# A change to a kernel

A Trainium2 kernel in raw Bass. Each change is traced through the code before it is run; then its result is given, and at the end why.

## The inputs

From the reference program:

~~~python
kernel_name = 'mk_gps_d1_gnn_r8_a6d8d4'
~~~

The reference program's inputs, by name, type and shape:

~~~text
x: float32 [6250, 256]
src: int32 [200000]
dst: int32 [200000]
L0_gnn_W: float32 [256, 256]
L0_gnn_b: float32 [256]
L0_gnn_prelu_a: float32 [256]
L0_mix_W_qkv: float32 [256, 384]
L0_mix_W_out: float32 [128, 256]
L0_mix_b_out: float32 [256]
L0_ffn_Wg: float32 [256, 8]
L0_ffn_bg: float32 [8]
L0_ffn_bias: float32 [8]
L0_ffn_W1: float32 [8, 256, 512]
L0_ffn_b1: float32 [8, 512]
L0_ffn_W2: float32 [8, 512, 256]
L0_ffn_b2: float32 [8, 256]
~~~

## The kernel

This version passes the check below. Parts that the changes do not touch are left out, as marked.

~~~python
from contextlib import ExitStack
import concourse.bass as bass
from concourse import mybir
F32 = mybir.dt.float32
BF16 = mybir.dt.bfloat16
I32 = mybir.dt.int32
U32 = mybir.dt.uint32
ALU = mybir.AluOpType
ACT = mybir.ActivationFunctionType
AX_X = mybir.AxisListType.X
P = 128
NODES, D = 6250, 256
EDGES = 200000
KC = D // P
HEADS, HEAD = 4, 32
HID = HEADS * HEAD
EXPERTS, EXPERT_DIM = 8, 512
FC = EXPERT_DIM // P
EPS = 1e-5
BLOCKS = -(-NODES // P)
LAST_ROWS = NODES - (BLOCKS - 1) * P
# ... lines 22 to 32 left out
PARTS = 3
# ... lines 34 to 37 left out
PER_GROUP = 2
ALL_GROUPS = TILES // GROUP
SLICE = 7
# ... lines 41 to 44 left out
SECTIONS = ALL_GROUPS // SLICE // SECTION
# ... lines 46 to 48 left out
BEFORE_COUNT = 18
AFTER_COUNT = 3
SPLIT = BEFORE_COUNT + 2 * SECTIONS + AFTER_COUNT
PER_SEVENTH = (BLOCKS - SPLIT) // 7
QUAD = 4
QUADS = (BLOCKS - 1) // QUAD
OFF_GRID = 1.0e6
def gps_layer(nc, x, src, dst, w_gnn, b_gnn, prelu_a, w_qkv, w_out, b_out, w_gate, b_gate, gate_bias,
              w1, b1, w2, b2, out, table, xnt):
    assert EDGES <= TILES * P and GROUPS == 4 and BLOCKS % 2 == 1
    with ExitStack() as ctx:
        def sb(name, shape, dt=F32):
            return ctx.enter_context(nc.sbuf_tensor(name, shape, dt))
        def sem(name):
            return ctx.enter_context(nc.semaphore(name))
        def wait(eng, semaphore, value):
            if isinstance(value, int) and value <= 0:
                return
            eng.wait_ge(semaphore, value)
        s_passed = {name: sem(f"s_passed_{name}") for name in ("act", "dve", "pool", "pe")}
        def passed(eng, name):
            eng.sem_inc(s_passed[name], 1)
# ... lines 71 to 119 left out
        x_all = acc_region[:, 0:BLOCKS * D].rearrange("p (b d) -> p b d", d=D)
# ... lines 121 to 127 left out
        assert 4 * D + SEVENTH * PARTS * D // 2 <= kv_at
        gathered = g_region[:, :].rearrange("p (t d) -> p t d", d=PARTS * D)
        base_bc = w_region[:, 2 * D:2 * D + COLS // GROUP]
        def words(at, n, dt=F32):
            return g_region[:, 2 * at:2 * (at + n)].bitcast(dt)
# ... lines 133 to 145 left out
        assert slot + COLS <= g_words - COLS
# ... lines 147 to 155 left out
        assert SECTIONS * STACK * REACH <= 2 * COLS and SECTIONS * REACH <= 512
# ... lines 157 to 159 left out
        group_at = GROUP * PARTS * D // 2
        hot_g = words(group_at, 2 * GROUP * P // 2).bitcast(BF16).rearrange("p (r t n) -> p r t n", r=2, t=GROUP)
        iota_n = words(group_at + GROUP * P, P)
        shifted = words(group_at + GROUP * P + P, 4 * GROUP)
        xt_buf = x_ld[:, :, :].rearrange("p r (k n) -> p r k n", k=KC)
        wgnn_sb = x2_t[:, :, :, :].rearrange("p r k n -> p r (k n)")
        hid_flat = hid_t[:, :, :, :].rearrange("p r f n -> p (r f n)")
        stat6 = hid_flat[:, 0:6 * BLOCKS].rearrange("p (b s) -> p b s", s=6)
        ln = hid_flat[:, 6 * BLOCKS:14 * BLOCKS].rearrange("p (r b) -> p r b", r=8)
        b1_rows = agg_t[0:EXPERTS * FC, 0, :]
        rows = xt_ld[:, :, :, :].rearrange("p r k n -> p (r k n)")[0:1, :]
        rows2 = h_ld[:, :, :, :].rearrange("p r k n -> p (r k n)").bitcast(F32)[0:1, 0:D + 2 * EXPERTS]
        exp_t = [acc[:, :, :].rearrange("p r d -> p (r d)"), hid_flat[:, 0:QUAD * P]]
        exp_n = [x2_t[:, :, :, :].rearrange("p r k n -> p (r k n)"), hid_flat[:, QUAD * P:2 * QUAD * P]]
        kmax7 = gate[:, 0, :]
        ctx_m, ctx_mt = tmp[:, 0:P], tmp[:, P:2 * P]
        ctx_w = xn2[:, :]
# ... lines 177 to 183 stand in the diff
        s_ident = sem("s_ident")
        s_const = sem("s_const")
        s_rawf = sem("s_rawf")
        s_turned = sem("s_turned")
        s_src = sem("s_src")
        s_dst = sem("s_dst")
        s_cast = sem("s_cast")
        s_base = sem("s_base")
        s_basebc = sem("s_basebc")
        s_var = sem("s_var")
        s_std = sem("s_std")
        s_ln = sem("s_ln")
        s_bn = sem("s_bn")
        s_bc = sem("s_bc")
        s_slice = sem("s_slice")
        s_counted = sem("s_counted")
        s_bccopied = sem("s_bccopied")
        s_deg = sem("s_deg")
        s_zeros = sem("s_zeros")
        s_xn = sem("s_xn")
        s_tr = sem("s_tr")
        s_xt = sem("s_xt")
# ... lines 206 to 216 stand in the diff
                body(0, 0)
                body(1, 1)
                lo = 2
            fours = (hi - lo) // 4
            if fours > 1:
                with eng.Fori(0, fours) as four:
                    for n in range(4):
                        body(four * 4 + (lo + n), (lo + n) % 2)
                lo += 4 * fours
            for b in range(lo, hi):
                body(b, b % 2)
        def row(ap):
# ... lines 229 to 235 stand in the diff
                act.activation(xn_buf[:, r, :], row(x_all[:, bass.ds(b, 1), :]), ACT.Identity,
                               scale=ln[:, 5, bass.ds(b, 1)], bias=ln[:, 6, bass.ds(b, 1)]).then_inc(s_xn, 1)
# ... lines 238 to 250 stand in the diff
                act.copy(row(x_all[:, bass.ds(b, 1), :]), ps_hv[r][:, 0:D])
                act.copy(kv_all[:, bass.ds(b, 1), :, :].rearrange("p a r n -> p (a r n)"),
                         ps_hv[r][:, D:2 * D]).then_inc(s_kept, 1)
            def body(b, r):
# ... lines 255 to 264 stand in the diff
                wait(pe, s_kept, b - 1)
                for k in range(KC):
                    pe.matmul(ps_hv[r][:, 0:D], xt_buf[:, r, k, :], wgnn_sb[:, k, :],
                              start=(k == 0), stop=(k == KC - 1))
                for k in range(KC):
                    pe.matmul(ps_hv[r][:, D:D + P], xt_buf[:, r, k, :], wqkv_sb[:, k, 2 * HID:3 * HID],
                              start=(k == 0), stop=(k == KC - 1))
                for k in range(KC):
                    last = pe.matmul(ps_hv[r][:, D + P:D + 2 * P], wqkv_sb[:, k, HID:2 * HID],
                                     xt_buf[:, r, k, :], start=(k == 0), stop=(k == KC - 1))
                last.then_inc(s_hv, 1)
            def body(b, r):
                pe.wait_ge(s_xn, b + 1)
                wait(pe, s_xt, b - 1)
                for k in range(KC):
                    last = pe.transpose(ps_tr[r][:, k * P:(k + 1) * P], xn_buf[:, r, k * P:(k + 1) * P], ident[:])
                last.then_inc(s_tr, 1)
# ... lines 282 to 287 stand in the diff
                whole = (CHUNKS - 1) * P * P
                rest = FULL_TILES - (CHUNKS - 1) * P
                sp.wait_ge(s_pad, 3)
                for n, edges in ((1, dst), (0, src)):
                    raw = raw_i[:, n * COLS:(n + 1) * COLS].rearrange("t (c e) -> t c e", e=P)
                    sp.dma_start(raw[:, 0:CHUNKS - 1, :],
                                 edges[0:whole].rearrange("(c t e) -> t c e", t=P, e=P)).then_inc(s_edges[n], 16)
                    sp.dma_start(raw[0:rest, CHUNKS - 1, :],
# ... lines 296 to 308 stand in the diff
                sp.dma_start(b2_f, b2).then_inc(s_wb, 16)
                for to, bias in ((rows[:, 0:D], b_gnn), (rows[:, D:2 * D], prelu_a), (rows2[:, 0:D], b_out),
                                 (rows2[:, D:D + EXPERTS], b_gate),
                                 (rows2[:, D + EXPERTS:D + 2 * EXPERTS], gate_bias)):
                    sp.dma_start(to, bias.rearrange("(a n) -> a n", a=1)).then_inc(s_wb, 16)
                sp.wait_ge(s_split, 5)
                for i in range(PARTS):
                    for j in range(PARTS):
                        at = (i * PARTS + j) * EXPERTS
                        sp.dma_start(b2_parts[at:at + EXPERTS, :], b2_split[:, j, :]).then_inc(s_wb, 16)
                sp.wait_ge(s_wb, (9 + PAIRS_OF_PARTS) * 16)
            @block.gpsimd
            def _(pool):
                last = (CHUNKS - 1) * P
                pool.memset(raw_i[:, last:COLS], 0).then_inc(s_pad, 1)
                pool.memset(raw_i[:, COLS + last:2 * COLS], -1).then_inc(s_pad, 1)
                pool.memset(x_all[:, BLOCKS - 1, :], 0.0).then_inc(s_pad, 1)
                pool.memset(eps_sb[:], EPS).then_inc(s_const, 1)
                pool.memset(ones[:], 1.0).then_inc(s_const, 1)
                pool.memset(ident[:], 0.0).then_inc(s_ident, 1)
                pool.wait_ge(s_ident, 1)
                pool.affine_select(out=ident[:], in_=ident[:], compare_op=ALU.not_equal, fill=1.0, base=0,
                                   pattern=[[-1, P]], channel_multiplier=1).then_inc(s_ident, 1)
                pool.iota(iota_w[:], [[1, WINDOW]], base=0, channel_multiplier=0,
                          allow_small_or_imprecise_dtypes=True).then_inc(s_const, 1)
                pool.memset(small[0:1, 256:258], 0.0).then_inc(s_const, 1)
                pool.iota(ramp, [[PER_GROUP, COLS // GROUP], [0, GROUP]], base=-PER_GROUP, channel_multiplier=0,
# ... lines 336 to 341 stand in the diff
                for n in (1, 0):
                    pe.wait_ge(s_rawf, 2 - n)
                    for c in range(CHUNKS):
                        last = pe.transpose(psum[4 * n + c // 4][:, c % 4 * P:(c % 4 + 1) * P],
                                            raw_f[:, n * COLS + c * P:n * COLS + (c + 1) * P], ident[:])
                    last.then_inc(s_turned, 1)
                pe.wait_ge(s_src, 1)
                pe.wait_ge(s_dst, 1)
                pe.wait_ge(s_w, 2 * 16)
                body, products = project_pe(pe)
                over_blocks(pe, body, 0, 6)
                pe.wait_ge(s_base, 1)
                pe.wait_ge(s_const, 6)
                pe.matmul(psum[7][:, 0:COLS // GROUP], ones[0:1, :], small[0:1, 0:COLS // GROUP],
                          start=True, stop=True).then_inc(s_basebc, 1)
                over_blocks(pe, body, 6, 8)
                pe.wait_ge(s_wb, 9 * 16)
                pe.matmul(psum[5][:, 0:2 * D], ones[0:1, :], rows, start=True, stop=True)
# ... lines 360 to 366 left out
                over_blocks(pe, body, 8, BEFORE_COUNT)
# ... lines 368 to 374 left out
                def slice_(section, i, r):
                    pe.wait_ge(s_slice, section * SECTION + (i + 1))
                    area = ps_count[:, bass.ds(section * HALF_BANK, STACK * REACH)].rearrange(
                        "p (t c) -> p t c", t=STACK)
                    for g in range(SLICE):
                        at = (i * SLICE + g) * PER_GROUP
                        for t in range(g * GROUP, (g + 1) * GROUP, STACK):
                            last = pe.matmul(area[:, :, at:at + HI],
# ... lines 383 to 387 left out
                with pe.Fori(0, SECTIONS) as section:
                    for i in range(SECTION):
                        slice_(section, i, i % 2)
                        if i % 2 == 1:
                            body(section * 2 + (BEFORE_COUNT + i // 2), i // 2)
                zeros(False).then_inc(s_counted, 1)
                over_blocks(pe, body, SPLIT - AFTER_COUNT, SPLIT)
                pe.wait_ge(s_deg, 1)
                for h in range(P // LO):
                    pe.matmul(psum[5][:, 0:BLOCKS], select[:, h, :],
                              deg_lo[:, PER_GROUP:PER_GROUP + DEG_COLS].rearrange(
                                  "p (b h) -> p b h", h=P // LO)[:, :, h],
                              start=(h == 0), stop=(h == P // LO - 1))
                pe.matmul(psum[6][:, 0:1], ones[0:STACK * LO, :], flag[0:STACK * LO, 0:1], start=True, stop=True)
                pe.matmul(psum[6][:, 1:2], ones[0:1, :], flag[0:1, 2:3], start=True, stop=True)
                pe.matmul(psum[6][:, 2:3], ones[:], flag[:, 3:4], start=True, stop=True).then_inc(s_deg, 1)
            @block.scalar
            def _(act):
                act.wait_ge(s_turned, 2)
                for b in range(4):
                    m = min(512, COLS - 512 * b)
# ... lines 409 to 415 stand in the diff
                    act.activation(ln[:, 4, lo:hi], ln[:, 3, lo:hi], ACT.Sqrt, bias=eps_sb[:, 0:1]).then_inc(s_std, 1)
                roots(0)
                act.wait_ge(s_ln, 1)
                over_blocks(act, body, 0, 2)
                roots(1)
                over_blocks(act, body, 2, 4)
                act.wait_ge(s_ln, 2)
                over_blocks(act, body, 4, 8)
                for n in range(2, 6):
                    roots(n)
                act.wait_ge(s_basebc, 1)
                act.copy(base_bc, psum[7][:, 0:COLS // GROUP]).then_inc(s_bccopied, 1)
                act.wait_ge(s_bc, 1)
                act.copy(bgnn_bc[:], psum[5][:, 0:D])
                act.copy(prelu_bc[:], psum[5][:, D:2 * D])
                act.copy(bout_bc[:], psum[6][:, 0:D])
                act.copy(b1_t[:], psum[6][:, D:D + EXPERTS * FC])
                act.copy(gate_bc[:], psum[6][:, 3 * P:3 * P + EXPERTS]).then_inc(s_bccopied, 1)
                act.wait_ge(s_ln, 6)
                over_blocks(act, body, 8, SPLIT)
            @block.vector
            def _(dve):
                chain = [0]
                def link(ins):
                    chain[0] += 1
                    ins.then_inc(s_bn, 1)
# ... lines 442 to 454 stand in the diff
                    chain[0] += hi - lo
                    dve.wait_ge(s_bn, chain[0])
                    st = lambda m: stat6[:, lo:hi, m]
                    to = lambda m: ln[:, m, lo:hi]
                    link(dve.tensor_tensor(to(0), st(1), st(4), ALU.add))
                    link(dve.tensor_scalar(to(0), to(0), 0.5, None, ALU.mult))
                    link(dve.tensor_tensor(to(1), st(1), st(4), ALU.subtract))
                    link(dve.tensor_scalar(to(1), to(1), 0.5, None, ALU.mult))
                    link(dve.tensor_tensor(to(1), to(1), to(1), ALU.mult))
                    link(dve.tensor_tensor(to(2), st(2), st(5), ALU.add))
                    dve.scalar_tensor_tensor(out=to(3), in0=to(2), scalar=1.0 / D, in1=to(1),
                                             op0=ALU.mult, op1=ALU.add).then_inc(s_var, 1)
                def norms(n):
                    lo, hi = X_LOADS[n]
                    dve.wait_ge(s_std, n + 1)
                    link(dve.reciprocal(ln[:, 5, lo:hi], ln[:, 4, lo:hi]))
                    dve.scalar_tensor_tensor(out=ln[:, 6, lo:hi], in0=ln[:, 0, lo:hi], scalar=-1.0,
                                             in1=ln[:, 5, lo:hi], op0=ALU.mult, op1=ALU.mult).then_inc(s_ln, 1)
                dve.memset(hid_zero, 0.0).then_inc(s_zeros, 1)
                dve.wait_ge(s_const, 6)
                for n in (1, 0):
                    dve.wait_ge(s_edges[n], 3 * 16)
                    dve.tensor_copy(raw_f[:, n * COLS:(n + 1) * COLS],
                                    raw_i[:, n * COLS:(n + 1) * COLS]).then_inc(s_rawf, 1)
                variances(0)
                dve.wait_ge(s_turned, 1)
                for b in range(4):
                    m = min(512, COLS - 512 * b)
                    last = dve.tensor_copy(dst_t[:, 512 * b:512 * b + m], psum[4 + b][:, 0:m])
                last.then_inc(s_dst, 1)
                norms(0)
                variances(1)
                dve.wait_ge(s_dst, 1)
                first = small.bitcast(I32)[0:1, 0:COLS // GROUP]
                link(dve.tensor_copy(first, dst_t[0:1, :].rearrange("p (g t) -> p g t", t=GROUP)[:, :, 0]))
                link(dve.tensor_scalar(base[:], first, -LO, None, ALU.bitwise_and))
                dve.tensor_copy(small[0:1, 0:COLS // GROUP], base[:]).then_inc(s_base, 1)
# ... lines 492 to 504 stand in the diff
                    for digit, hot, width in ((digit_lo, hot_lo, LO), (digit_hi, hot_hi, HI)):
                        tiles = digit[:, bass.ds(n * (SLICE * GROUP), SLICE * GROUP)]
                        last = dve.tensor_tensor(
                            hot[:, r, :, :],
                            iota_w[:, 0:width].unsqueeze(1).to_broadcast([P, SLICE * GROUP, width]),
                            tiles.unsqueeze(2).to_broadcast([P, SLICE * GROUP, width]), ALU.is_equal)
                    last.then_inc(s_slice, 1)
                for r in range(2):
                    slice_(r, r, True)
                dve.wait_ge(s_bccopied, 1)
                groups = "p (g t) -> p g t"
                link(dve.tensor_tensor(rel[:].rearrange(groups, t=GROUP), dst_t.rearrange(groups, t=GROUP),
                                       base_bc.unsqueeze(2).to_broadcast(
                                           [P, COLS // GROUP, GROUP]), ALU.subtract))
                span = small[:, 480:488]
                dve.tensor_reduce(span[:, 0:1], rel[:, 0:FULL_TILES], AX_X, ALU.min)
                link(dve.tensor_reduce(span[:, 1:2], rel[:, 0:FULL_TILES], AX_X, ALU.max))
# ... lines 522 to 537 left out
                def part(ins):
# ... lines 539 to 541 left out
                part(dve.tensor_copy(b2_split[:, 0, :], b2_f))
                part(dve.tensor_tensor(b2_rest, b2_f, b2_split[:, 0, :], ALU.subtract))
                part(dve.tensor_copy(b2_split[:, 1, :], b2_rest))
                part(dve.tensor_tensor(b2_rest, b2_rest, b2_split[:, 1, :], ALU.subtract))
                part(dve.tensor_copy(b2_split[:, 2, :], b2_rest))
# ... lines 547 to 549 left out
                with dve.Fori(1, ALL_GROUPS // SLICE // 2) as pair:
# ... lines 551 to 582 left out
        with nc.Block() as block:
# ... lines 584 to 588 left out
            def _(dve):
                dve.wait_ge(r_iota, 1)
                with dve.If(dve.value_load(flag_i[0:1, 0:1], min_val=0, max_val=1) > 0):
                    dve.tensor_scalar(rel[:], rel[:], OFF_GRID, None, ALU.subtract)
                    with dve.Fori(0, ALL_GROUPS) as g:
                        as_i = lambda n: shifted[:, n * GROUP:(n + 1) * GROUP].bitcast(I32)
                        dve.tensor_copy(as_i(0), dst_t[:, bass.ds(g * GROUP, GROUP)]).then_inc(r_digit, 1)
# ... lines 596 to 608 left out
            def _(pe):
                with pe.If(pe.value_load(flag_i[0:1, 0:1], min_val=0, max_val=1) > 0):
                    pe.matmul(hist[:, 0:BLOCKS], hid_zero[:, 0:P], hid_zero[:, 0:BLOCKS], start=True, stop=False,
                              skip_group_check=True)
                    with pe.Fori(0, ALL_GROUPS) as g:
# ... lines 614 to 627 left out
        def over_sevenths(eng, body):
            for n in range(SEVENTH):
                body(0, n, n, n % 2)
            with eng.Fori(0, (7 - 1) // 2) as pair:
                for half in range(2):
                    for n in range(SEVENTH):
                        c = pair * 2 + (1 + half)
                        body(c, n, c * SEVENTH + n, (1 + half + n) % 2)
        with nc.Block() as block:
            @block.vector
            def _(dve):
# ... lines 639 to 643 left out
                def body(c, n, b, r):
                    if n == 0 and at_least(c, 1):
                        dve.tensor_reduce(kmax7[:, bass.ds(c - 1, 1)],
                                          kv_all[:, bass.ds((c - 1) * SEVENTH, SEVENTH), 1, :],
                                          mybir.AxisListType.XY, ALU.max)
                    dve.wait_ge(s_hi, b + 1)
                    wait(dve, s_low, b - (SEVENTH - 1))
                    dve.scalar_tensor_tensor(out=rest_buf[:, n, :], in0=row(x_all[:, bass.ds(b, 1), :]),
                                             scalar=dinv[:, bass.ds(b, 1)], in1=parts[:, n, 0, :],
                                             op0=ALU.mult, op1=ALU.subtract).then_inc(s_rest, 1)
                    if n > 0:
                        second_part(n - 1, b - 1)
                    if n == SEVENTH - 1:
                        second_part(n, b)
                over_sevenths(dve, body)
                last = BLOCKS - 1
                dve.tensor_reduce(kmax7[:, 6:7], kv_all[:, last - SEVENTH + 1:last, 1, :],
                                  mybir.AxisListType.XY, ALU.max)
                dve.tensor_reduce(kmax7[:, 7:8], kv_all[:, last, 1, 0:LAST_ROWS], AX_X, ALU.max
                                  ).then_inc(s_dinv, 1)
                dve.wait_ge(s_dinv, 2)
                dve.tensor_reduce(kmax[:, 1:2], kmax7, AX_X, ALU.max).then_inc(s_dinv, 1)
                dve.wait_ge(s_dinv, 3)
                dve.tensor_scalar(kmax[:, 0:1], kmax[:, 1:2], -1.0, None, ALU.mult)
            @block.gpsimd
            def _(pool):
                def body(c, n, b, r):
                    pool.wait_ge(s_mid, b + 1)
                    pool.tensor_tensor(parts[:, n, 2, :], rest_buf[:, n, :], parts[:, n, 1, :],
                                       ALU.subtract).then_inc(s_low, 1)
                over_sevenths(pool, body)
            @block.sync
            def _(sp):
                def store(c, n, b, r):
# ... lines 678 to 688 stand in the diff
                    if at_least(c, 1):
                        act.wait_ge(s_table[n], c * 16)
                    passed(act, "act")
                    act.activation(parts[:, n, 0, :], row(x_all[:, bass.ds(c * SEVENTH + n, 1), :]), ACT.Copy,
                                   scale=dinv[:, bass.ds(c * SEVENTH + n, 1)]).then_inc(s_hi, 1)
                def seventh(c, parity):
                    last = isinstance(c, int) and c == 6
                    for n in range(PER_SEVENTH):
                        b, r = c * PER_SEVENTH + (SPLIT + n), (SPLIT + parity * PER_SEVENTH + n) % 2
                        body(b, r)
                        first_part(c, 3 * n)
                        first_part(c, 3 * n + 1)
                        if not last or n == 0:
# ... lines 702 to 708 stand in the diff
                    first_part(c, 6)
                seventh(0, 0)
                with act.Fori(0, 2) as pair:
                    for half in range(2):
                        seventh(pair * 2 + (1 + half), (1 + half) % 2)
                seventh(5, 1)
                seventh(6, 0)
            @block.tensor
            def _(pe):
                body, products = project_pe(pe)
                over_blocks(pe, body, SPLIT, BLOCKS)
                products(BLOCKS - 1, 0)
        s_zero = sem("s_zero")
        def table_is_stored(eng):
            for n in range(SEVENTH):
                eng.wait_ge(s_table[n], 16 * 7)
        g_idx = sem("g_idx")
# ... lines 726 to 731 left out
        with nc.Block() as block:
            @block.vector
            def _(dve):
                with dve.If(dve.value_load(flag_i[0:1, 0:1], min_val=0, max_val=1) > 0):
# ... lines 736 to 738 left out
                    with dve.Fori(0, ALL_GROUPS) as g:
                        dve.tensor_copy(index[:, 0:GROUP], src_t[:, bass.ds(g * GROUP, GROUP)]).then_inc(g_idx, 1)
                        dve.tensor_copy(moved, dst_t[:, bass.ds(g * GROUP, GROUP)]).then_inc(g_shift, 1)
                        with dve.Fori(0, BLOCKS) as b:
# ... lines 743 to 749 left out
                            dve.tensor_tensor(acc_t[:, :, bass.ds(b * P, P)], acc_t[:, :, bass.ds(b * P, P)],
# ... lines 751 to 753 left out
            def _(pool):
                with pool.If(pool.value_load(flag_i[0:1, 0:1], min_val=0, max_val=1) > 0):
                    table_is_stored(pool)
                    with pool.Fori(0, ALL_GROUPS) as g:
                        pool.wait_ge(g_idx, g + 1)
                        passed(pool, "pool")
                        for t in range(GROUP):
                            pool.indirect_dma_start(
                                out=gathered[:, t, :], out_offset=None, in_=table[:, :],
                                in_offset=bass.IndirectOffsetOnAxis(ap=index[:, t:t + 1], axis=0)
                            ).then_inc(g_in, 16)
            @block.tensor
            def _(pe):
                with pe.If(pe.value_load(flag_i[0:1, 0:1], min_val=0, max_val=1) > 0):
                    with pe.Fori(0, ALL_GROUPS) as g:
                        pe.wait_ge(g_in, (g + 1) * (16 * GROUP))
                        passed(pe, "pe")
                        with pe.Fori(0, BLOCKS) as b:
                            pe.wait_ge(g_hot, g * BLOCKS + b + 1)
                            for c in range(KC):
                                for n in range(PARTS * GROUP):
                                    t, part = n // PARTS, n % PARTS
                                    at = part * D + c * P
                                    last = pe.matmul(ps_gen[:, c, :], gathered[:, t, at:at + P],
# ... lines 778 to 829 left out
        def over_steps(eng, body):
# ... lines 831 to 834 left out
            with eng.Fori(0, PAIRS - 1) as pair:
# ... lines 836 to 840 left out
        with nc.Block() as block:
            @block.sync
            def _(sp):
                def load_w1(e):
                    sp.dma_start(w1_sb[:, e, :, :], w1[e].rearrange("(k p) f -> p k f", p=P)).then_inc(s_w1[e], 16)
                def load_w2(e):
                    sp.dma_start(w2_sb[:, e, :, :], w2[e].rearrange("(f p) d -> p f d", p=P)).then_inc(s_w2[e], 16)
                def load(b, r, n):
                    wait(sp, s_res, (b - 1) * RES_OPS)
                    at = b * P
                    sp.dma_start(x_ld[0:n, r, :], x[bass.ds(at, n), :]).then_inc(s_ld[r], 16)
                    sp.dma_start(xt_ld[:, r, :, :].rearrange("p k n -> p (k n)"),
                                 xnt[bass.ds(b, 1), :, :].rearrange("a p n -> (a p) n")).then_inc(s_ld[r], 16)
                    sp.dma_start(h_ld[:, r, :, :].rearrange("p k d -> p (k d)"), table[bass.ds(at, P), :]).then_inc(s_ld[r], 16)
                def store(b, r, n):
                    sp.wait_ge(s_out, EXPERTS * (b + 1))
                    sp.dma_start(out[bass.ds(b * P, n), :], acc[0:n, r, :]).then_inc(s_store[r], 16)
                def body(s, r, agg, experts, stage):
                    if agg:
                        load(s, r, LAST_ROWS if isinstance(s, int) and s == BLOCKS - 1 else P)
                    if isinstance(s, int) and s == 0:
                        for e in range(2 * EXPERTS):
                            over = (e + 1) * FC * D - kv_at
                            if over > 0:
                                sp.wait_ge(s_exp_used, min(-(-over // (QUAD * 2 * P)), QUADS + 1))
                            if e < EXPERTS:
                                load_w1(e)
                            else:
                                load_w2(e - EXPERTS)
# ... lines 870 to 877 stand in the diff
                sp.wait_ge(s_store[1], 16 * (BLOCKS // 2))
            @block.gpsimd
            def _(pool):
                table_is_stored(pool)
                with pool.Fori(0, BLOCKS) as s:
                    for q in range(GROUPS):
                        pool.wait_ge(s_idx, s * GROUPS + (q + 1))
                        passed(pool, "pool")
                        for t in range(q * GROUP, (q + 1) * GROUP):
                            pool.indirect_dma_start(
                                out=gathered[:, t, :], out_offset=None, in_=table[:, :],
                                in_offset=bass.IndirectOffsetOnAxis(ap=index[:, t:t + 1], axis=0)
                            ).then_inc(s_gath[q], 16)
            @block.scalar
            def _(act):
                def body(s, r, agg, experts, stage):
                    b, rb = s - 1, 1 - r
                    def relu(e):
                        if not experts:
                            return
                        at = (s - 2) * EXPERTS + e
                        act.wait_ge(s_h1, at + 1)
                        wait(act, s_h2, at - 1)
# ... lines 901 to 904 left out
                    if isinstance(s, int) and s == 0:
                        def exps(n, r):
                            act.activation(exp_t[r].rearrange("p (b n) -> p b n", n=P),
                                           kv_all[:, bass.ds(n * QUAD, QUAD), 1, :], ACT.Exp,
# ... lines 909 to 911 left out
                        with act.Fori(1, QUADS // 2) as pair:
# ... lines 913 to 917 left out
                        act.activation(exp_t[0][:, 0:LAST_ROWS], kv_all[:, BLOCKS - 1, 1, 0:LAST_ROWS], ACT.Exp,
# ... lines 919 to 929 left out
                    if stage:
# ... lines 931 to 933 left out
                        act.copy(agg_t[:], acc_t[:, :, bass.ds(b * P, P)]).then_inc(s_aggt, 1)
# ... lines 935 to 951 left out
            def _(dve):
                def one_hot(s, q):
                    tiles = rel[:, bass.ds(s * STEP_TILES + q * GROUP, GROUP)]
# ... lines 955 to 958 left out
                def fetch(s, q):
                    dve.tensor_copy(index[:, q * GROUP:(q + 1) * GROUP],
                                    src_t[:, bass.ds(s * STEP_TILES + q * GROUP, GROUP)]).then_inc(s_idx, 1)
                def add(s, q):
                    g = s * GROUPS + q
                    at = dve.value_load(base[0:1, bass.ds(g, 1)], min_val=0, max_val=NODES - 1)
# ... lines 965 to 968 left out
                    window = acc_t[:, :, bass.ds(at, WINDOW)]
# ... lines 970 to 974 left out
                def body(s, r, agg, experts, stage):
# ... lines 976 to 978 left out
                    def combine(e):
                        if not experts:
                            return
                        at = (s - 2) * EXPERTS + e
                        dve.wait_ge(s_h2, at + 1)
                        wait(dve, s_out, at)
# ... lines 985 to 1004 left out
                    if stage:
# ... lines 1006 to 1018 left out
                        dve.scalar_tensor_tensor(out=t1, in0=t0, scalar=dinv[:, bass.ds(b, 1)], in1=bgnn_bc[:],
# ... lines 1020 to 1096 left out
                def attention_sums(third):
# ... lines 1098 to 1101 left out
                    lo = third * (QUADS // 6)
                    if third == 0:
                        quad(0, 0)
                        quad(1, 1)
                        lo = 1
                    with dve.Fori(lo, (third + 1) * (QUADS // 6)) as pair:
                        for r in range(2):
                            quad(pair * 2 + r, r)
                    if third == 2:
                        quad(QUADS, 0, LAST_ROWS, P)
                def attention_matrix():
# ... lines 1113 to 1116 left out
                    for h in range(HEADS):
                        at = slice(h * HEAD, (h + 1) * HEAD)
                        last = dve.tensor_scalar(ctx_m[at, at], ps_y[0][at, at], flag[at, 3:4], HEAD ** -0.5,
# ... lines 1120 to 1136 left out
            def _(pe):
                def attention_sums(third):
# ... lines 1139 to 1145 left out
                    def products(n, r, rows_of=(P,) * QUAD):
                        pe.wait_ge(s_exp_n, n + 1)
                        first, final = isinstance(n, int) and n == 0, isinstance(n, int) and n == QUADS
                        for j, m in enumerate(rows_of):
                            e = exp_n[r][0:m, j * P:(j + 1) * P]
                            pe.matmul(ps_y[0][:, 0:P], e, row(kv_all[0:m, bass.ds(n * QUAD + j, 1), 0, :]),
# ... lines 1152 to 1155 left out
                    lo = third * (QUADS // 6)
                    if third == 0:
# ... lines 1158 to 1160 left out
                        lo = 1
                    with pe.Fori(lo, (third + 1) * (QUADS // 6)) as pair:
# ... lines 1163 to 1165 left out
                    if third == 2:
                        turn(QUADS, 0, (LAST_ROWS,))
                        products(QUADS - 1, 1)
                        products(QUADS, 0, (LAST_ROWS,))
# ... lines 1170 to 1183 left out
                def body(s, r, agg, experts, stage):
                    b, rb = s - 1, 1 - r
                    def aggregate(q):
# ... lines 1187 to 1192 left out
                        for c in range(KC):
                            for n in range(PARTS * GROUP):
                                t, at = n // PARTS, n % PARTS * D + c * P
                                last = pe.matmul(ps_agg[q % 2][:, c * WINDOW:(c + 1) * WINDOW],
                                                 gathered[:, q * GROUP + t, at:at + P], hot_w[:, q % 2, t, :],
                                                 start=(n == 0), stop=(n == PARTS * GROUP - 1))
                        last.then_inc(s_agg, 1)
                    def up(e):
                        at = (s - 2) * EXPERTS + e
                        wait(pe, s_relu, at - 1)
# ... lines 1203 to 1210 left out
                    def down(e):
                        at = (s - 2) * EXPERTS + e
                        pe.wait_ge(s_relu, at + 1)
                        wait(pe, s_out, at - 1)
# ... lines 1215 to 1267 left out
                    for e in range(EXPERTS):
# ... lines 1269 to 1272 left out
                        for piece in after.get(e, ()):
                            if stage or piece not in work:
                                piece()
# ... lines 1276 to 1279 left out
def kernel(**inputs):
# ... lines 1281 to 1286 left out
    for name in _INS:
        a = _np.ascontiguousarray(inputs[name])
        arrays[f"in_{name}"] = a
        args.append(nc.dram_tensor(f"in_{name}", a.shape, _mybir.dt.from_np(a.dtype), kind="ExternalInput").ap())
    f32 = _mybir.dt.float32
    args.append(nc.dram_tensor("out_0", (NODES, D), f32, kind="ExternalOutput").ap())
    args.append(nc.dram_tensor("table", (BLOCKS * P, PARTS * D), _mybir.dt.bfloat16, kind="Internal").ap())
    args.append(nc.dram_tensor("xnt", (BLOCKS, P, D), f32, kind="Internal").ap())
# ... lines 1295 to 1297 left out
~~~

## The check

Each version is built for the chip and then run in the instruction-level simulator with its race detector on. The run must end, and the outputs must be finite and agree with the reference within bounds. A version can fail by a data race, a semaphore race, a deadlock, NaN or inf, wrong values, a read of memory that it has not written, or a refusal by the build. The simulator fills memory that was never written with NaN and refuses most reads of bytes that still belong to an earlier tile.

## Change 1, to the kernel above

~~~diff
--- before.py
+++ after.py
@@ -177,7 +177,7 @@
         wq_t = hid_t[:, 1, 0:KC, :]
         s_pad = sem("s_pad")
         s_edges = [sem("s_edges_src"), sem("s_edges_dst")]
-        s_x = [sem(f"s_x{n}") for n in range(6)]
+        s_x = [sem(f"s_x{n}") for n in range(-(-BLOCKS // 4))]
         s_w = sem("s_w")
         s_wb = sem("s_wb")
         s_split = sem("s_split")
@@ -206,11 +206,12 @@
         s_hv = sem("s_hv")
         s_kept = sem("s_kept")
         s_spill = [sem(f"s_spill{r}") for r in range(2)]
+        s_spilled = [sem(f"s_spilled{r}") for r in range(2)]
         ps_tr = [psum[0], psum[1]]
         ps_hv = [psum[2], psum[3]]
         ps_count = psum_all[0:STACK * LO, 4 * 512:4 * 512 + SECTIONS * HALF_BANK]
         assert STACK * REACH <= HALF_BANK and SECTIONS * HALF_BANK <= 4 * 512
-        assert (BLOCKS - SPLIT) % 7 == 0
+        assert (BLOCKS - SPLIT) % 7 == 0 and PER_SEVENTH == 2 and SPLIT % 2 == 1
         X_LOADS = [(0, 4), (4, 12), (12, 24), (24, 36), (36, 48), (48, 49)]
         def over_blocks(eng, body, lo, hi):
             if lo == 0:
@@ -229,7 +230,7 @@
             return ap.rearrange("p a d -> p (a d)")
         def at_least(b, n):
             return not isinstance(b, int) or b >= n
-        def project_act(act):
+        def project_act(act, in_table):
             def scale(b, r):
                 wait(act, s_tr, b - 1)
                 passed(act, "act")
@@ -238,13 +239,11 @@
             def turned(b, r):
                 act.wait_ge(s_tr, b + 1)
                 wait(act, s_hv, b - 1)
-                if at_least(b, 2):
+                if in_table and at_least(b, SPLIT + 1):
+                    act.wait_ge(s_spilled[r], (b - (SPLIT - 1 + r)) * 8)
+                elif at_least(b, 2):
                     act.wait_ge(s_spill[r], (b - r) * 8)
                 act.copy(xt_buf[:, r, :, :].rearrange("p k n -> p (k n)"), ps_tr[r][:, 0:D]).then_inc(s_xt, 1)
-            def spill(b, r):
-                act.wait_ge(s_xt, b + 1)
-                act.dma_start(xnt[bass.ds(b, 1), :, :].rearrange("a p n -> (a p) n"),
-                              xt_buf[:, r, :, :].rearrange("p k n -> p (k n)")).then_inc(s_spill[r], 16)
             def keep(b, r):
                 act.wait_ge(s_hv, b + 1)
                 passed(act, "act")
@@ -255,10 +254,9 @@
                 scale(b, r)
                 if at_least(b, 1):
                     turned(b - 1, 1 - r)
-                    spill(b - 1, 1 - r)
                 if at_least(b, 2):
                     keep(b - 2, r)
-            return body, turned, spill, keep
+            return body, turned, keep
         def project_pe(pe):
             def products(b, r):
                 pe.wait_ge(s_xt, b + 1)
@@ -282,6 +280,10 @@
                 if at_least(b, 1):
                     products(b - 1, 1 - r)
             return body, products
+        def spill(eng, semaphores, b, r):
+            eng.wait_ge(s_xt, b + 1)
+            eng.dma_start(xnt[bass.ds(b, 1), :, :].rearrange("a p n -> (a p) n"),
+                          xt_buf[:, r, :, :].rearrange("p k n -> p (k n)")).then_inc(semaphores[r], 16)
         with nc.Block() as block:
             @block.sync
             def _(sp):
@@ -296,13 +298,18 @@
                                  edges[whole:FULL_TILES * P].rearrange("(t e) -> t e", e=P)).then_inc(s_edges[n], 16)
                     sp.dma_start(raw[rest:rest + 1, CHUNKS - 1, 0:LAST_EDGES],
                                  edges[FULL_TILES * P:EDGES].rearrange("(a e) -> a e", a=1)).then_inc(s_edges[n], 16)
+                under_way = []
                 for n, (lo, hi) in enumerate(X_LOADS[:-1]):
-                    sp.dma_start(x_all[:, lo:hi, :],
-                                 x[lo * P:hi * P, :].rearrange("(b p) d -> p b d", p=P)).then_inc(s_x[n], 16)
+                    for at in range(lo, hi, 4):
+                        if len(under_way) >= 2:
+                            sp.wait_ge(*under_way.pop(0))
+                        sp.dma_start(x_all[:, at:at + 4, :], x[at * P:(at + 4) * P, :].rearrange(
+                            "(b p) d -> p b d", p=P)).then_inc(s_x[at // 4], 16)
+                        under_way.append((s_x[at // 4], 16))
                     if n == 0:
                         sp.dma_start(wgnn_sb, w_gnn.rearrange("(k p) d -> p k d", p=P)).then_inc(s_w, 16)
                         sp.dma_start(wqkv_sb[:], w_qkv.rearrange("(k p) d -> p k d", p=P)).then_inc(s_w, 16)
-                sp.dma_start(x_all[0:LAST_ROWS, BLOCKS - 1, :], x[(BLOCKS - 1) * P:NODES, :]).then_inc(s_x[5], 16)
+                sp.dma_start(x_all[0:LAST_ROWS, BLOCKS - 1, :], x[(BLOCKS - 1) * P:NODES, :]).then_inc(s_x[-1], 16)
                 sp.dma_start(wout_sb[:], w_out).then_inc(s_wb, 16)
                 sp.dma_start(wgate_sb[:], w_gate.rearrange("(k p) d -> p k d", p=P)).then_inc(s_wb, 16)
                 sp.dma_start(b1_rows, b1.rearrange("e (f n) -> (e f) n", n=P)).then_inc(s_wb, 16)
@@ -336,6 +343,7 @@
                           allow_small_or_imprecise_dtypes=True).then_inc(s_const, 1)
                 pool.iota(small[0:1, 258:258 + ALL_GROUPS], [[P, BLOCKS], [0, GROUPS]], base=0,
                           channel_multiplier=0, allow_small_or_imprecise_dtypes=True).then_inc(s_const, 1)
+                over_blocks(pool, lambda b, r: spill(pool, s_spill, b, r), 0, SPLIT - 1)
             @block.tensor
             def _(pe):
                 pe.wait_ge(s_ident, 2)
@@ -409,7 +417,7 @@
                     last = act.copy(src_t[:, 512 * b:512 * b + m], psum[b][:, 0:m])
                 last.then_inc(s_src, 1)
                 act.wait_ge(s_const, 6)
-                body, turned, spill, keep = project_act(act)
+                body, turned, keep = project_act(act, False)
                 def roots(n):
                     lo, hi = X_LOADS[n]
                     act.wait_ge(s_var, n + 1)
@@ -442,13 +450,14 @@
                     dve.wait_ge(s_bn, chain[0])
                 def variances(n):
                     lo, hi = X_LOADS[n]
-                    dve.wait_ge(s_x[n], 16)
+                    for piece in range(lo // 4, -(-hi // 4)):
+                        dve.wait_ge(s_x[piece], 16)
                     moments = lambda b: dve.bn_stats(row(stat6[:, bass.ds(b, 1), :]),
                                                      row(x_all[:, bass.ds(b, 1), :])).then_inc(s_bn, 1)
                     if hi - lo > 4:
-                        with dve.Fori(0, (hi - lo) // 4) as four:
-                            for j in range(4):
-                                moments(four * 4 + (lo + j))
+                        with dve.Fori(0, 2) as part:
+                            for j in range((hi - lo) // 2):
+                                moments(part * ((hi - lo) // 2) + (lo + j))
                     else:
                         for b in range(lo, hi):
                             moments(b)
@@ -492,13 +501,13 @@
                 norms(1)
                 for n in range(2, 6):
                     variances(n)
+                for n in range(2, 6):
+                    norms(n)
                 dve.wait_ge(s_turned, 2)
                 link(dve.tensor_copy(whole_i, dst_t))
                 dve.tensor_scalar(digit_lo, whole_i, LO - 1, None, ALU.bitwise_and)
                 link(dve.tensor_scalar(digit_i, whole_i, 4, None, ALU.arith_shift_right))
                 link(dve.tensor_tensor(digit_hi, digit_i, ramp, ALU.subtract))
-                for n in range(2, 6):
-                    norms(n)
                 def slice_(n, r, first):
                     if not first:
                         dve.wait_ge(s_counted, n - 1)
@@ -678,11 +687,17 @@
                     sp.wait_ge(s_low, b + 1)
                     sp.dma_start(table[bass.ds(b * P, P), :],
                                  parts[:, n, :, :].rearrange("p r d -> p (r d)")).then_inc(s_table[n], 16)
-                over_sevenths(sp, store)
+                def body(c, n, b, r):
+                    store(c, n, b, r)
+                    if n in (2, 5):
+                        m = SPLIT - 1 + (n == 5)
+                        spill(sp, s_spilled, c * PER_SEVENTH + m, m % 2)
+                over_sevenths(sp, body)
+                spill(sp, s_spilled, BLOCKS - 1, 0)
             @block.scalar
             def _(act):
                 act.activation(dinv[:], dinv[:], ACT.Sqrt).then_inc(s_root, 1)
-                body, turned, spill, keep = project_act(act)
+                body, turned, keep = project_act(act, True)
                 act.wait_ge(s_dinv, 1)
                 def first_part(c, n):
                     act.wait_ge(s_kept, c * SEVENTH + (n + 1))
@@ -702,7 +717,6 @@
                             first_part(c, 3 * n + 2)
                     if last:
                         turned(BLOCKS - 1, 0)
-                        spill(BLOCKS - 1, 0)
                         keep(BLOCKS - 2, 1)
                         first_part(c, 5)
                         keep(BLOCKS - 1, 0)
@@ -870,8 +884,9 @@
                     if experts:
                         last = isinstance(s, int) and s == BLOCKS + 1
                         store(s - 2, r, LAST_ROWS if last else P)
-                sp.wait_ge(s_spill[0], 16 * (BLOCKS // 2 + 1))
-                sp.wait_ge(s_spill[1], 16 * (BLOCKS // 2))
+                for r in range(2):
+                    sp.wait_ge(s_spill[r], 16 * ((SPLIT - 1) // 2))
+                    sp.wait_ge(s_spilled[r], 16 * ((BLOCKS - SPLIT + 2 - r) // 2))
                 table_is_stored(sp)
                 over_steps(sp, body)
                 sp.wait_ge(s_store[0], 16 * (BLOCKS // 2 + 1))
~~~

### Trace

1. The hunks, in order.
 - `s_x` grows from 6 to `-(-BLOCKS // 4)` semaphores.
 - `s_spilled` (two) is new, and an assert asks for `PER_SEVENTH == 2` and an odd `SPLIT`.
 - `project_act(act, in_table)`: `turned` chooses between `s_spilled` and `s_spill`. The ACT `spill` is removed, and `body` no longer calls it.
 - A shared `spill(eng, semaphores, b, r)` reads `xt_buf` and writes `xnt`.
 - SP loads x in pieces of four blocks, at most two waited pieces under way.
 - Pool runs the spills of blocks 0 to `SPLIT - 2` in the first block.
 - `variances` waits per piece and loops twice instead of by fours.
 - `norms(2..5)` move ahead of the digit work on DVE.
 - In the table block SP interleaves spills with stores; ACT loses `spill(BLOCKS - 1, 0)`.
 - The final SP waits are recounted.

2. Constants. `BLOCKS` is 49 and `LAST_ROWS` is 106. The assert forces `PER_SEVENTH` 2, so 49 - `SPLIT` lies from 14 to 20 and divides by 7: `SPLIT` is 35. Then 18 + 2·`SECTIONS` + 3 = 35 gives `SECTIONS` 7. The calls `seventh(0..6)` with two bodies each cover blocks 35 to 48, which agrees. 35 is odd, so the assert holds.

3. Piecewise x loads. `X_LOADS[:-1]` yields `at` = 0, 4, ..., 44, so indices 0 to 11; `s_x[-1]` is index 12 and takes the ragged block. `variances(1)` waits pieces 1, 2; `variances(4)` waits 9 to 11; `variances(5)` has 48//4 = 12 up to 13, so piece 12. Each semaphore has one DMA of 16, so no wait can be met by a mixture. At `at` = 8 SP waits `s_x[0]` >= 16, and at `at` = 44 it waits `s_x[9]`. These loads depend only on SP's earlier waits, so the pacing cannot close a cycle. Slices `at:at + 4` end at block 48 and stay inside the rows of x.

4. The moments loop. For (4, 12), `part * 4 + (4 + j)` gives 4 to 11; for (12, 24), `part * 6 + (12 + j)` gives 12 to 23. Each range is visited once, so `chain[0] += hi - lo` still matches the `s_bn` increments. `part` is local to `variances`, so the later `def part(ins)` is not disturbed.

5. Pool spills. `over_blocks(pool, ..., 0, SPLIT - 1)` runs blocks 0 and 1, then eight trips of four, blocks 2 to 33. Parity is `(lo + n) % 2` with `lo` 2, which equals block parity. ACT's `body` in the first block turns blocks 0 to 33 (`turned(b - 1)` up to b = 34), so `s_xt` reaches 34 and the last Pool wait, 34, is met. Each parity gets 17 spills, 272.
 The operands: `xt_buf` is in SBUF (PE reads it as a moving operand), `xnt` is in DRAM; Pool may issue an ordinary DMA. No PSUM is involved. Pool's earlier work waits only on its own `s_ident`, so nothing holds it back from reaching the loop.

6. Reuse of `xt_buf` in the first block. `turned(2, 0)` waits `s_spill[0]` >= 16, the spill of block 0; `turned(33, 1)` waits 256, sixteen odd spills, 1 to 31. Could two DMAs of one parity be in flight on one semaphore? The spill of b + 2 needs `s_xt` >= b + 3, which comes from `turned(b + 2)`, which waited for the full count of spill b. The Trainium skill's DMA page warns that a shared semaphore can fill from two DMAs in flight; this ordering keeps them apart.

7. The handover. In the table block `seventh(0, 0)` has integer b = 35, r = 1, and calls `turned(34, 0)`. `at_least(34, 36)` is false, so it waits `s_spill[0]` >= 272, the seventeen even spills up to 32. `turned(35, 1)` waits `s_spill[1]` >= 272, odd spills up to 33. `turned(36, 0)` waits `s_spilled[0]` >= (36 - 34)·8 = 16, the spill of 34. `turned(37, 1)` waits (37 - 35)·8 = 16, the spill of 35. `turned(48, 0)` waits 112, seven spills, 34 to 46. Register values of b begin at 37 there, and `turned(b - 1)` at 36, where taking the `s_spilled` branch is right.

8. SP's spills. With m = 34 for n = 2 and 35 for n = 5, trip c spills 2c + 34 on semaphore 0 and 2c + 35 on semaphore 1: 34, 35 up to 46, 47, then 48 on semaphore 0. Totals are 8 and 7. The closing waits are 16·((49 - 35 + 2)//2) = 128 and 16·(15//2) = 112, and agree. `s_spill` closes at 16·17 for both. `xnt` is thus wholly written before `over_steps` reads it or reloads `x_ld`.

9. Does SP's order close a cycle? Spill 34 stands behind `store(0, 2)`, which needs `s_low` 3, hence `second_part(2)`, issued in DVE's trip n = 3 after `s_hi` >= 4. ACT issues `first_part(0, 3)` before body(37), which is where `turned(36)` needs spill 34. Spill 35 stands behind `store(0, 5)`, which needs DVE's trip n = 6 and `first_part(0, 6)`, also ahead of body(37). The spills' own waits, `s_xt` >= 35 and 36, come from bodies 35 and 36.
 A middle trip: in `seventh(3)`, body(41) calls `turned(40)`, needing spill 38, issued at c = 2, n = 2 after `first_part(2, 3)`; that is earlier on ACT.

10. The tail is tightest. `turned(48, 0)` needs spill 46, behind `store(6, 2)`: `s_low` 45, so `second_part` of b = 44, issued in trip b = 45 after `s_hi` >= 46. That is `first_part(6, 3)`, whose `s_kept` need is 46; body(48) has kept block 46, count 47, and issues `first_part(6, 3)` and `(6, 4)` before `turned(48, 0)`. It closes. Spill 47 sits behind `store(6, 5)`, which needs `first_part(6, 6)` after `keep(48)`; that waits on nothing from spill 47. The internals of `second_part` are left out.

11. Moving `norms(2..5)` earlier. DVE now waits `s_std` 3 to 6 before the digits. ACT's `roots(2..5)` come after `over_blocks(act, body, 4, 8)`, which needs PE bodies up to 7. PE body 6 waits `s_base`, which DVE raises before `norms(1)`; `s_dst` is earlier still; `s_var` 3 to 6 come from `variances(2..5)` just above. Nothing on that path needs the digits or `s_slice`. No cycle. `digit_hi` is linked before `slice_` reads it, and that later completion on the in-order DVE queue follows `digit_lo` too.

12. The move also drops one implied order: `s_ln` >= 6 once told ACT that the digits were done, before `keep` of later blocks writes `kv_all`. Do `whole_i` or `digit_i` share bytes with later `kv_all` blocks? Their declarations are left out. The printed `gathered` and `words` are views of `g_region`, while the assert against `kv_at` and the `load_w1` waits tie `kv_all` to the expert-weight area. No printed line shows an overlap, but this stays the part least open to inspection.

13. Semaphores grow by nine in all. The skill overview gives 256 per core; the printed names stay well below that, though some are left out. SBUF does not grow.

14. Weighing: every count, parity and cyclic dependency traced closes. The riskiest new access is the spill read of `xt_buf` on SP against ACT's rewrite; `act.wait_ge(s_spilled[r], (b - (SPLIT - 1 + r)) * 8)` closes it. The remaining doubt is the lost order of step 12, a possible data race. The forecast is a pass.

Verdict before the run: it passes the check (chance of passing: 80 in 100).

### Result

The version passed the check.

## Why change 1 passed

A near version failed with a semaphore race:

~~~text
SemaphoreRace: SP (I-66) waits for semaphore $108 s_x1 >= 16, which can be met by SP (I-62) (incremented it to 16) and also by SP (I-64) (incremented it to 32): on hardware the wait may pass after either.
~~~

From that version to this one (the hunks that bear on the fault; 8 others are left out):

~~~diff
--- before.py
+++ after.py
@@ -178,5 +178,5 @@
         s_pad = sem("s_pad")
         s_edges = [sem("s_edges_src"), sem("s_edges_dst")]
-        s_x = [sem(f"s_x{n}") for n in range(6)]
+        s_x = [sem(f"s_x{n}") for n in range(-(-BLOCKS // 4))]
         s_w = sem("s_w")
         s_wb = sem("s_wb")
@@ -302,10 +305,10 @@
                             sp.wait_ge(*under_way.pop(0))
                         sp.dma_start(x_all[:, at:at + 4, :], x[at * P:(at + 4) * P, :].rearrange(
-                            "(b p) d -> p b d", p=P)).then_inc(s_x[n], 16)
-                        under_way.append((s_x[n], 16 * ((at - lo) // 4 + 1)))
+                            "(b p) d -> p b d", p=P)).then_inc(s_x[at // 4], 16)
+                        under_way.append((s_x[at // 4], 16))
                     if n == 0:
                         sp.dma_start(wgnn_sb, w_gnn.rearrange("(k p) d -> p k d", p=P)).then_inc(s_w, 16)
                         sp.dma_start(wqkv_sb[:], w_qkv.rearrange("(k p) d -> p k d", p=P)).then_inc(s_w, 16)
-                sp.dma_start(x_all[0:LAST_ROWS, BLOCKS - 1, :], x[(BLOCKS - 1) * P:NODES, :]).then_inc(s_x[5], 16)
+                sp.dma_start(x_all[0:LAST_ROWS, BLOCKS - 1, :], x[(BLOCKS - 1) * P:NODES, :]).then_inc(s_x[-1], 16)
                 sp.dma_start(wout_sb[:], w_out).then_inc(s_wb, 16)
                 sp.dma_start(wgate_sb[:], w_gate.rearrange("(k p) d -> p k d", p=P)).then_inc(s_wb, 16)
@@ -448,5 +451,6 @@
                 def variances(n):
                     lo, hi = X_LOADS[n]
-                    dve.wait_ge(s_x[n], 16 * -(-(hi - lo) // 4))
+                    for piece in range(lo // 4, -(-hi // 4)):
+                        dve.wait_ge(s_x[piece], 16)
                     moments = lambda b: dve.bn_stats(row(stat6[:, bass.ds(b, 1), :]),
                                                      row(x_all[:, bass.ds(b, 1), :])).then_inc(s_bn, 1)
~~~

The change splits the x loads into pieces of four blocks and paces them with `sp.wait_ge(*under_way.pop(0))` once two are under way. That wait is where it could break most easily. It stays right because each piece has its own semaphore: `.then_inc(s_x[at // 4], 16)` followed by `under_way.append((s_x[at // 4], 16))`. Indices 0 to 11 each get one DMA, and `s_x[-1]` is index 12, so 16 can be reached in one way only. `variances` waits for every piece it needs.

The near version kept six semaphores and appended `16 * ((at - lo) // 4 + 1)`. For the range (4, 12), the pieces at 4 and 8 both increment `s_x1`. Before the piece at 12 is issued, SP waits for 16 while both are under way. The message says that I-62 and I-64 can each meet I-66's wait; likely those are the pieces at 4 and 8.

The deciding rule comes from the message, and the Trainium skill's DMA page agrees: one semaphore per in-flight slot. There the wait at fault only paced loads, since `variances` waited for 32. Its harm on a chip was not run.

The move of spills to Pool and SP holds through `s_spill` and `s_spilled`, whose counts close at 272 for both parities, and at 128 and 112.

The trace in hindsight. The forecast was right. Step 3 decided it: it gave each piece one semaphore and one DMA of 16, "so no wait can be met by a mixture", which is the fault of the near version. Step 11 is false in one detail: it says that ACT's `over_blocks(act, body, 4, 8)` needs PE bodies up to 7, but `turned(6)` waits for `s_tr` >= 7 and `keep(5)` for `s_hv` >= 6, which PE body 6 already supplies; its conclusion, no cycle, stands. Recounted: `SPLIT` 35, 17 Pool spills per parity, 8 and 7 SP spills, nine new semaphores. Step 14 ranked the `s_spilled` wait as the riskiest access; the near run points at the paced loads instead. Step 10 rested partly on the left-out `second_part`, step 12 on left-out declarations, step 13 on left-out semaphore names. The pass settles their doubts for the simulator; the chip was not run.

To carry over. When one load is split into several DMAs and an intermediate count is waited on, check that the increment of each later DMA on the same semaphore is ordered after that wait or after the increments that it counts; a semaphore for each piece removes the ambiguity.
